# A change to a kernel

A Trainium2 kernel in raw Bass. Each change is traced through the code before it is run; then its result is given, and at the end why.

## The inputs

From the reference program:

~~~python
kernel_name = 'mk_rec_standalone_d1_rec_r8_17aa39'
~~~

The reference program's inputs, by name, type and shape:

~~~text
r_seq: int32 [512, 200]
L0_rec_emb_table: float32 [12500, 128]
L0_rec_s_w: float32 [128, 512]
L0_rec_s_b: float32 [512]
~~~

## The kernel

This version passes the check below. Parts that the changes do not touch are left out, as marked.

~~~python
from contextlib import ExitStack
# ... lines 2 to 7 stand in the diff
AX = mybir.AxisListType.X
P = 128
STEPS = 3
def capsule_routing(nc, r_seq, table, s_w, s_b, out):
    BATCH, SEQ = r_seq.shape
    ITEMS, D = table.shape
    K = s_w.shape[1] // D
    assert D == P and BATCH % P == 0 and s_b.shape[0] == K * D
    CHUNKS = BATCH // P
    SLOTS = 64
    HALVES = P // SLOTS
    TILES = P // HALVES
    PAIRS = TILES * HALVES
    COLS = PAIRS * K
    BLOCK = 8
    BLOCKS = TILES // BLOCK
    FILL = 4
# ... lines 25 to 27 left out
    GROUP = FILL * P
    GROUPS = -(-ITEMS // GROUP)
    STAGES = 8
# ... lines 31 to 81 stand in the diff
        slot_weight = sb("slot_weight", [P, HALVES, SLOTS])
        overflow = sb("overflow", [P, CHUNKS])
        overflow_any = sb("overflow_any", [P, 1])
        flag = sb("flag", [1, 1], I32)
# ... lines 86 to 91 stand in the diff
        newestT = sb("newestT", [P, P])
# ... lines 93 to 102 stand in the diff
        shifted = factor
        peak = sb("peak", [P, PAIRS])
        total = sb("total", [P, PAIRS])
        ratio = sb("ratio", [P, PAIRS])
# ... lines 107 to 120 stand in the diff
        bias_rep_ready = sem("bias_rep_ready")
        ones_ready = sem("ones_ready")
# ... lines 123 to 125 left out
        setup_out = sem("setup_out")
        slots_ready = sem("slots_ready")
        slotsT_ready = sem("slotsT_ready")
        index_ready = sem("index_ready")
# ... lines 130 to 136 stand in the diff
        caps_ps_ready = sem("caps_ps_ready")
        squares_ready = sem("squares_ready")
# ... lines 139 to 143 left out
        proj_ready = sem("proj_ready")
        logits_ready = sem("logits_ready")
        shifted_ready = sem("shifted_ready")
        expd_ready = sem("expd_ready")
        coef_ready = sem("coef_ready")
        match_in_ready = sem("match_in_ready")
        match_ready = sem("match_ready")
        match_shifted = sem("match_shifted")
        match_expd = sem("match_expd")
# ... lines 153 to 169 stand in the diff
        g_coef = coef[:, 0:HALF * K].rearrange("p (i k) -> p i k", k=K)
        g_exp = expd[:, 0:HALF * K].rearrange("p (i k) -> p i k", k=K)
        g_exponent = shifted[:, 0:HALF * K].rearrange("p (i k) -> p i k", k=K)
# ... lines 173 to 197 left out
        g_match_shifted = sem("g_match_shifted")
        g_match_expd = sem("g_match_expd")
# ... lines 200 to 206 stand in the diff
        def wanted(engine):
# ... lines 208 to 223 stand in the diff
            sp.dma_start(seq[:, :, :], r_seq.rearrange("(c p) s -> p c s", p=P)).then_inc(seq_in, 16)
            sp.dma_start(w[:, :], s_w).then_inc(params_in, 16)
            sp.dma_start(bias_row, s_b.unsqueeze(0)).then_inc(params_in, 16)
# ... lines 227 to 230 left out
            for g in range(GROUPS):
                parts, s = group_parts(g), g % STAGES
                if g >= STAGES:
                    sp.wait_ge(trans_full, fill_at[("table", g - STAGES)] + 1)
                sp.dma_start(stage[0:parts, s * GROUP:(s + 1) * GROUP],
                             table[g * GROUP:g * GROUP + parts * FILL, :].rearrange("(p j) d -> p (j d)", j=FILL)
                             ).then_inc(table_in[s], 16)
            for m in range(CHUNKS * STORES):
# ... lines 239 to 254 stand in the diff
            nc.gpsimd.memset(weight[:, :, :, :], 0.0).then_inc(zeroed, 1)
# ... lines 256 to 275 stand in the diff
                nc.gpsimd.indirect_dma_start(
                    out=newest[:, :], out_offset=None, in_=table,
                    in_offset=bass.IndirectOffsetOnAxis(ap=newest_index[:, c:c + 1], axis=0)
# ... lines 279 to 290 left out
        def _(act):
            def fill_out(n):
                act.wait_ge(trans_full, n + 1)
                f = fills[n]
                src = trans[n % 2]
# ... lines 296 to 311 stand in the diff
                nc.scalar.activation(expd[:, :], shifted[:, :], ACT.Exp).then_inc(match_expd, 1)
            act.wait_ge(wT_ps_ready, 1)
            nc.scalar.copy(wT[:, :], score[0][:, :]).then_inc(setup_out, 1)
            act.wait_ge(bias_ps_ready, 1)
# ... lines 316 to 336 stand in the diff
                    nc.scalar.activation(squares[:, :], caps_ps[:, :], ACT.Square).then_inc(squares_ready, 1)
                    act.wait_ge(norm_ready, v + 1)
                    nc.scalar.activation(length[:, :], norm[:, :], ACT.Ln, bias=tiny[:, 0:1]).then_inc(ln_ready, 1)
                    act.wait_ge(ln_ready, v + 1)
                    nc.scalar.activation(length[:, :], length[:, :], ACT.Exp, scale=0.5).then_inc(length_ready, 1)
                    if c >= 1:
                        for _ in range(GAPS[2 * i]):
                            score_out(c - 1, next(gap))
# ... lines 345 to 351 stand in the diff
                                nc.scalar.activation(expd[:, :], shifted[:, :], ACT.Exp).then_inc(expd_ready, 1)
# ... lines 353 to 357 left out
            with wanted(act):
                main_path_over(act)
                with act.Fori(0, BATCH) as n:
                    act.wait_ge(g_trans_ready, n + 1)
                    nc.scalar.copy(g_rowsT, trans[0][:, 0:HALF * P]).then_inc(g_rowsT_ready, 1)
                    for i in range(STEPS):
                        act.wait_ge(g_acc_ready, n * STEPS + (i + 1))
                        nc.scalar.copy(sums[:, 0:K], acc[:, 0:K]).then_inc(g_sums_ready, 1)
                        act.wait_ge(g_caps_ps_ready, n * STEPS + (i + 1))
                        nc.scalar.activation(squares[:, 0:K], caps_ps[:, 0:K], ACT.Square).then_inc(g_squares_ready, 1)
                        act.wait_ge(g_norm_ready, n * STEPS + (i + 1))
                        nc.scalar.activation(length[:, 0:K], norm[:, 0:K], ACT.Ln, bias=tiny[:, 0:1]
                                             ).then_inc(g_ln_ready, 1)
                        act.wait_ge(g_ln_ready, n * STEPS + (i + 1))
                        nc.scalar.activation(length[:, 0:K], length[:, 0:K], ACT.Exp, scale=0.5
                                             ).then_inc(g_length_ready, 1)
                        if i < STEPS - 1:
                            act.wait_ge(g_proj_ps_ready, n * (STEPS - 1) + (i + 1))
                            nc.scalar.copy(proj[:, 0:K], acc[:, 8:8 + K]).then_inc(g_proj_ready, 1)
                            act.wait_ge(g_shifted_ready, n * (STEPS - 1) + (i + 1))
                            nc.scalar.activation(g_exp, g_exponent, ACT.Exp).then_inc(g_expd_ready, 1)
                    act.wait_ge(g_match_shifted, n + 1)
                    nc.scalar.activation(expd[:, 0:K], shifted[:, 0:K], ACT.Exp).then_inc(g_match_expd, 1)
# ... lines 381 to 389 stand in the diff
            steps = [0]
            def then(ins):
                steps[0] += 1
                ins.then_inc(dve_done, 1)
                dve.wait_ge(dve_done, steps[0])
            def prepare(c):
# ... lines 396 to 401 left out
                nc.vector.tensor_copy(newest_index[:, c:c + 1], eff[:, SEQ - 1:SEQ]).then_inc(newest_index_ready, 1)
# ... lines 403 to 412 left out
                for h in range(HALVES):
# ... lines 414 to 416 left out
                    last = nc.vector.tensor_single_scalar(slot_weight[:, h, 1:SLOTS], top[:, 1:SLOTS], 0.0, ALU.is_ge)
                last.then_inc(slots_ready, 1)
# ... lines 419 to 421 left out
                for h in range(HALVES):
                    here = slice(h * SLOTS, (h + 1) * SLOTS)
                    last = nc.vector.tensor_copy(index[here, c, :], lists[here, h * TILES:(h + 1) * TILES])
                last.then_inc(index_ready, 1)
                for h in range(HALVES):
                    here = slice(h * SLOTS, (h + 1) * SLOTS)
# ... lines 428 to 433 stand in the diff
                                            1.0 / K).then_inc(weight_ready, 1)
            def squash(dst, v):
# ... lines 436 to 439 left out
                then(nc.vector.reciprocal(factor[:, :], factor[:, :]))
                then(nc.vector.tensor_tensor(factor[:, :], norm[:, :], factor[:, :], ALU.mult))
# ... lines 442 to 457 stand in the diff
                    elif i < STEPS - 1:
                        then(squash(caps, v))
                        nc.vector.tensor_tensor(caps_sum[:, :], caps_sum[:, :], caps[:, :], ALU.add
                                                ).then_inc(caps_ready, 1)
# ... lines 462 to 498 stand in the diff
                def settle(ins):
                    setup[0] += 1
                    ins.then_inc(g_setup_done, 1)
# ... lines 502 to 507 stand in the diff
                for c in range(CHUNKS):
                    settle(nc.vector.tensor_copy(raw, seq[:, c, :]))
# ... lines 510 to 512 left out
                    nc.vector.tensor_scalar(eff, eff, 0.0, float(ITEMS - 1), ALU.max, ALU.min).then_inc(g_listed, 1)
                    dve.wait_ge(g_listed_ps, c + 1)
                    for i, count in enumerate((P, REST)):
                        nc.vector.tensor_copy(g_index[0:count, i, c * P:(c + 1) * P],
                                              lists[0:count, i * P:(i + 1) * P])
                        last = nc.vector.tensor_copy(g_named[0:count, i, c * P:(c + 1) * P],
                                                     lists[0:count, (2 + i) * P:(3 + i) * P])
                    last.then_inc(g_lists_read, 1)
                    dve.wait_ge(g_lists_read, c + 1)
                with dve.Fori(0, BATCH) as n:
                    done = [0]
# ... lines 524 to 577 left out
                nc.vector.tensor_copy(total[:, 0:1], total[:, 0:1]).then_inc(g_final_ready, 1)
        @block.tensor
        def _(pe):
# ... lines 581 to 587 stand in the diff
                    for j in range(FILL):
                        at = (g % STAGES) * GROUP + j * D
# ... lines 590 to 599 stand in the diff
                if c >= 1:
                    pe.wait_ge(weight_ready, c)
                nc.tensor.transpose(lists[:, 0:P], slot_index[:, :, :].rearrange("p h s -> p (h s)"), ident[:, :])
                nc.tensor.transpose(lists[:, P:2 * P], slot_weight[:, :, :].rearrange("p h s -> p (h s)"), ident[:, :])
                nc.tensor.matmul(lists[0:1, 2 * P:3 * P], counts[:, 0:1], ident[:, :], start=True, stop=True
                                 ).then_inc(slotsT_ready, 1)
            def score_unit(c, j):
                u = c * UNITS + j
# ... lines 608 to 620 stand in the diff
            for k in range(K):
                last = nc.tensor.transpose(score[0][:, k * P:(k + 1) * P], w[:, k * D:(k + 1) * D], ident[:, :])
            last.then_inc(wT_ps_ready, 1)
            nc.tensor.matmul(score[1][:, :], ones[0:1, :], bias_row, start=True, stop=True
                             ).then_inc(bias_ps_ready, 1)
# ... lines 626 to 685 stand in the diff
                        for _ in range(GAPS[2 * i]):
                            score_unit(c - 1, next(gap))
# ... lines 688 to 715 stand in the diff
                main_path_over(pe)
                for c in range(CHUNKS):
# ... lines 718 to 720 left out
                    for i, part in enumerate((slice(0, P), slice(P, SEQ))):
                        count = part.stop - part.start
                        nc.tensor.transpose(lists[0:count, i * P:(i + 1) * P], eff[:, part], ident[:, :])
                        last = nc.tensor.transpose(lists[0:count, (2 + i) * P:(3 + i) * P], is_masked[:, part],
                                                   ident[:, :])
                    last.then_inc(g_listed_ps, 1)
                with pe.Fori(0, BATCH) as n:
                    pe.wait_ge(g_gathered, n * (16 * HALF) + 16 * HALF)
                    for i in range(HALF):
                        last = nc.tensor.transpose(trans[0][:, i * P:(i + 1) * P], g_rows[:, i * D:(i + 1) * D],
# ... lines 731 to 793 left out
~~~

## The check

Each version is built for the chip and then run in the instruction-level simulator with its race detector on. The run must end, and the outputs must be finite and agree with the reference within bounds. A version can fail by a data race, a semaphore race, a deadlock, NaN or inf, wrong values, a read of memory that it has not written, or a refusal by the build. The simulator fills memory that was never written with NaN and refuses most reads of bytes that still belong to an earlier tile.

## Change 1, to the kernel above

~~~diff
--- before.py
+++ after.py
@@ -2,6 +2,8 @@
 import concourse.bass as bass
 from concourse import mybir
 F32 = mybir.dt.float32
+F16 = mybir.dt.float16
+BF16 = mybir.dt.bfloat16
 I32 = mybir.dt.int32
 ALU = mybir.AluOpType
 ACT = mybir.ActivationFunctionType
@@ -31,51 +33,53 @@
     UNIT = 500
     UNITS = ITEMS // UNIT
     assert UNITS * UNIT == ITEMS
-    STORE = 5
+    STORE = 1
     STORES = UNITS // STORE
+    SLOTS_OUT = 5
+    PARTS = 2
+    PEAKS = 5
     GAPS = [7, 4, 6, 4, 4]
     assert sum(GAPS) == UNITS and STORES * STORE == UNITS
     def group_parts(g):
         return min(GROUP, ITEMS - g * GROUP) // FILL
     assert all(group_parts(g) * FILL == min(GROUP, ITEMS - g * GROUP) for g in range(GROUPS))
-    def table_fills(block):
-        lead = GROUPS - 3 * BLOCKS
-        return range(0, 4 + lead) if block < 0 else range(
-            min(GROUPS, 4 + lead + 3 * block), min(GROUPS, 4 + lead + 3 * (block + 1)))
-    fills = [("table", g) for g in table_fills(-1)]
-    for c in range(CHUNKS):
-        for blk in range(BLOCKS):
-            fills += [("items", c, blk * (BLOCK // FILL) + q) for q in range(BLOCK // FILL)]
-            if c == 0:
-                fills += [("table", g) for g in table_fills(blk)]
+    fills = [("table", g) for g in range(GROUPS)]
+    fills += [("items", c, q) for c in range(CHUNKS) for q in range(TILES // FILL)]
     fill_at = {f: n for n, f in enumerate(fills)}
-    assert len(fills) == GROUPS + CHUNKS * TILES // FILL
-    last_table_fill = fill_at[("table", GROUPS - 1)]
+    reader = ["act" if f[0] == "table" or f[2] % 2 == 0 else "dve" for f in fills]
+    def reads(engine, n):
+        return reader[:n + 1].count(engine)
     ctx = ExitStack()
     with ctx:
         def sb(name, shape, dt=F32):
             return ctx.enter_context(nc.sbuf_tensor(name, shape, dt))
-        def bank(name):
-            return ctx.enter_context(nc.psum_tensor(name, [P, 512], F32))
+        def bank(name, banks=1):
+            return ctx.enter_context(nc.psum_tensor(name, [P, banks * 512], F32))
         def sem(name):
             return ctx.enter_context(nc.semaphore(name))
         tableT = sb("tableT", [P, ITEMS])
-        rows = [sb(f"rows{i}", [P, TILES * D]) for i in range(2)]
-        rowsT = sb("rowsT", [P, TILES * P])
-        outst = sb("outst", [P, 2, STORE * UNIT])
-        stage = rows[1]
+        rows = sb("rows", [P, TILES * D])
+        split = sb("split", [P, TILES, PARTS, D], F16)
+        splitT = sb("splitT", [P, TILES, PARTS, P], F16)
+        outst = sb("outst", [P, SLOTS_OUT, STORE * UNIT])
+        stage = split[:, :, :, :].rearrange("p t i d -> p (t i d)").bitcast(F32)
         w = sb("w", [P, K * D])
         wT = sb("wT", [P, K * D])
         bias_col = sb("bias_col", [P, K])
         bias_all = sb("bias_all", [P, K * D])
         bias_rep = sb("bias_rep", [P, K, P])
+        ident16 = sb("ident16", [P, P], F16)
+        table_peak = sb("table_peak", [P, PEAKS + 1])
+        scale_row = sb("scale_row", [1, 4], I32)
+        scale = sb("scale", [P, 2])
         row0 = sb("row0", [P, 1])
         masked_u = sb("masked_u", [1, K * D])
         ident = sb("ident", [P, P])
         ones = sb("ones", [P, P])
         tiny = sb("tiny", [P, 1])
         seq = sb("seq", [P, CHUNKS, SEQ], I32)
-        raw, eff, is_masked, is_last, keys = (outst[:, 0, i * SEQ:(i + 1) * SEQ] for i in range(5))
+        scratch = outst[:, :, :].rearrange("p m n -> p (m n)")
+        raw, eff, is_masked, is_last, keys = (scratch[:, i * SEQ:(i + 1) * SEQ] for i in range(5))
         top = sb("top", [P, 1 + SLOTS])
         counts = sb("counts", [P, 2])
         slot_index = sb("slot_index", [P, HALVES, SLOTS])
@@ -86,6 +90,7 @@
         index = sb("index", [P, CHUNKS, TILES], I32)
         weight = sb("weight", [P, CHUNKS, TILES, HALVES])
         weight_k = sb("weight_k", [P, CHUNKS, PAIRS])
+        weight_kb = sb("weight_kb", [P, CHUNKS, PAIRS], BF16)
         masked_k = sb("masked_k", [1, CHUNKS, PAIRS])
         newest_index = sb("newest_index", [P, CHUNKS], I32)
         newest = sb("newest", [P, D])
@@ -93,10 +98,14 @@
         sums = sb("sums", [P, COLS])
         squares = sb("squares", [P, COLS])
         bias_row = squares[0:1, :]
-        coef = sb("coef", [P, COLS])
+        coef_parts = sb("coef_parts", [P, 2, COLS])
+        coef = coef_parts[:, 0, :]
+        coef_low = sb("coef_low", [P, COLS], BF16)
         caps = sb("caps", [P, COLS])
         caps_sum = sb("caps_sum", [P, COLS])
-        proj = sb("proj", [P, COLS])
+        proj_parts = sb("proj_parts", [P, 2, COLS])
+        proj = proj_parts[:, 0, :]
+        proj_low = sb("proj_low", [P, COLS], BF16)
         length = squares
         expd = squares
         factor = sb("factor", [P, COLS])
@@ -107,14 +116,25 @@
         final = [sb(f"final{i}", [P, P]) for i in range(2)]
         trans = [bank("trans0"), bank("trans1")]
         score = [bank("score0"), bank("score1")]
-        acc = bank("acc")
+        acc = bank("acc", 2)
         caps_ps = bank("caps_ps")
         norm = bank("norm")
-        lists = bank("lists")
+        lists = norm
         seq_in = sem("seq_in")
         params_in = sem("params_in")
         table_in = [sem(f"table_in{i}") for i in range(STAGES)]
-        gathered = [sem(f"gathered{i}") for i in range(2 * BLOCKS)]
+        gathered = [sem(f"gathered{i}") for i in range(BLOCKS)]
+        ident16_ready = sem("ident16_ready")
+        table_peak_ready = sem("table_peak_ready")
+        table_peak_ps_ready = sem("table_peak_ps_ready")
+        scale_row_ready = sem("scale_row_ready")
+        scale_ps_ready = sem("scale_ps_ready")
+        scale_ready = sem("scale_ready")
+        w_scaled = sem("w_scaled")
+        high_ready = sem("high_ready")
+        low_ready = sem("low_ready")
+        newestT_ready = sem("newestT_ready")
+        proj_copied = sem("proj_copied")
         newest_in = sem("newest_in")
         ident_ready = sem("ident_ready")
         zeroed = sem("zeroed")
@@ -130,7 +150,7 @@
         newest_index_ready = sem("newest_index_ready")
         weight_ready = sem("weight_ready")
         trans_full = sem("trans_full")
-        trans_read = sem("trans_read")
+        trans_read = {"act": sem("trans_read_act"), "dve": sem("trans_read_dve")}
         newestT_ps_ready = sem("newestT_ps_ready")
         acc_ready = sem("acc_ready")
         sums_ready = sem("sums_ready")
@@ -153,17 +173,18 @@
         final_ready = sem("final_ready")
         score_ready = sem("score_ready")
         score_read = sem("score_read")
-        stored = [sem("stored0"), sem("stored1")]
+        stored = [sem(f"stored{i}") for i in range(SLOTS_OUT)]
         overflow_ready = sem("overflow_ready")
         overflow_ps_ready = sem("overflow_ps_ready")
         flag_ready = sem("flag_ready")
         dve_done = sem("dve_done")
         HALF = 2
         REST = SEQ - P
-        g_index = rowsT[:, 0:HALF * BATCH].bitcast(I32).rearrange("p (i n) -> p i n", i=HALF)
-        g_named = rowsT[:, HALF * BATCH:2 * HALF * BATCH].rearrange("p (i n) -> p i n", i=HALF)
-        g_final = rowsT[:, 2 * HALF * BATCH:(2 * HALF + 1) * BATCH]
-        g_rows, g_rowsT = rows[0][:, 0:HALF * D], rows[0][:, HALF * D:2 * HALF * D]
+        words = splitT[:, :, :, :].rearrange("p t i d -> p (t i d)").bitcast(F32)
+        g_index = words[:, 0:HALF * BATCH].bitcast(I32).rearrange("p (i n) -> p i n", i=HALF)
+        g_named = words[:, HALF * BATCH:2 * HALF * BATCH].rearrange("p (i n) -> p i n", i=HALF)
+        g_final = words[:, 2 * HALF * BATCH:(2 * HALF + 1) * BATCH]
+        g_rows, g_rowsT = rows[:, 0:HALF * D], rows[:, HALF * D:2 * HALF * D]
         g_live = peak[:, 0:HALF]
         g_index_now = index[:, 0, 0:HALF]
         g_named_now = ratio[:, 64:64 + HALF]
@@ -200,7 +221,7 @@
         g_final_ready = sem("g_final_ready")
         g_score_ready = sem("g_score_ready")
         g_score_read = sem("g_score_read")
-        g_stored = [sem("g_stored0"), sem("g_stored1")]
+        g_stored = [sem(f"g_stored{i}") for i in range(SLOTS_OUT)]
         g_setup_done = sem("g_setup_done")
         g_dve_done = sem("g_dve_done")
         G_STEPS = 31
@@ -208,16 +229,23 @@
             engine.wait_ge(flag_ready, 1)
             return engine.If(engine.value_load(flag[0:1, 0:1], min_val=0, max_val=1) != 0)
         def main_path_over(engine):
-            for i in range(2):
-                engine.wait_ge(stored[i], 16 * (CHUNKS * STORES // 2))
+            for i in range(SLOTS_OUT):
+                engine.wait_ge(stored[i], 16 * (CHUNKS * STORES // SLOTS_OUT))
         def by_k(t, k):
-            return t[:, :].rearrange("p (n k) -> p n k", k=K)[:, :, k]
-        def tile_cols(t, n):
-            return t[:, n * HALVES * K:(n + 1) * HALVES * K]
+            return t.rearrange("p (n k) -> p n k", k=K)[:, :, k]
         def each_k(t):
-            return t[:, :].rearrange("p (n k) -> p n k", k=K)
+            return t.rearrange("p (n k) -> p n k", k=K)
         def over_k(t):
             return t.unsqueeze(2).to_broadcast([P, PAIRS, K])
+        def top_half(t):
+            return t.bitcast(BF16).rearrange("... (n two) -> ... n two", two=2)[..., 1]
+        HK = HALVES * K
+        acc_parts = acc[:, :].rearrange("p (t i c) -> p t i c", i=2, c=HK)
+        acc_sides = acc[:, :].rearrange("p (t i c) -> p t c i", i=2, c=HK)
+        def by_tile(t):
+            return t.rearrange("p (t c) -> p t c", c=HK)
+        rows_by_tile = rows[:, :].rearrange("p (t d) -> p t d", d=D)
+        assert BLOCK // FILL == 2
         block = ctx.enter_context(nc.Block())
         @block.sync
         def _(sp):
@@ -239,16 +267,16 @@
                 c, part = divmod(m, STORES)
                 sp.wait_ge(score_read, (m + 1) * STORE)
                 sp.dma_start(out[c * P:(c + 1) * P, part * STORE * UNIT:(part + 1) * STORE * UNIT],
-                             outst[:, m % 2, :]).then_inc(stored[m % 2], 16)
+                             outst[:, m % SLOTS_OUT, :]).then_inc(stored[m % SLOTS_OUT], 16)
             main_path_over(sp)
             with wanted(sp):
                 for m in range(CHUNKS * STORES):
                     c, part = divmod(m, STORES)
                     sp.wait_ge(g_score_read, (m + 1) * STORE)
                     sp.dma_start(out[c * P:(c + 1) * P, part * STORE * UNIT:(part + 1) * STORE * UNIT],
-                                 outst[:, m % 2, :]).then_inc(g_stored[m % 2], 16)
-                for i in range(2):
-                    sp.wait_ge(g_stored[i], 16 * (CHUNKS * STORES // 2))
+                                 outst[:, m % SLOTS_OUT, :]).then_inc(g_stored[m % SLOTS_OUT], 16)
+                for i in range(SLOTS_OUT):
+                    sp.wait_ge(g_stored[i], 16 * (CHUNKS * STORES // SLOTS_OUT))
         @block.gpsimd
         def _(pool):
             nc.gpsimd.memset(ident[:, :], 0.0).then_inc(zeroed, 1)
@@ -256,20 +284,21 @@
             pool.wait_ge(zeroed, 1)
             nc.gpsimd.affine_select(out=ident[:, :], in_=ident[:, :], compare_op=ALU.not_equal, fill=1.0, base=0,
                                     pattern=[[-1, P]], channel_multiplier=1).then_inc(ident_ready, 1)
+            pool.wait_ge(ident_ready, 1)
+            nc.gpsimd.tensor_copy(ident16[:, :], ident[:, :]).then_inc(ident16_ready, 1)
             pool.wait_ge(params_in, 64)
             nc.gpsimd.tensor_copy(bias_rep[:, :, :], bias_col[:, :].unsqueeze(2).to_broadcast([P, K, P])
                                   ).then_inc(bias_rep_ready, 1)
             for c in range(CHUNKS):
                 pool.wait_ge(index_ready, c + 1)
-                if c == 1:
-                    pool.wait_ge(trans_full, last_table_fill + 1)
-                if c >= 2:
-                    pool.wait_ge(acc_ready, STEPS * (c - 1))
                 for t in range(TILES):
+                    if c >= 1 and t % BLOCK == 0:
+                        pool.wait_ge(high_ready, (c - 1) * BLOCKS + t // BLOCK + 1)
+                        pool.wait_ge(low_ready, (c - 1) * BLOCKS + t // BLOCK + 1)
                     nc.gpsimd.indirect_dma_start(
-                        out=rows[c % 2][:, t * D:(t + 1) * D], out_offset=None, in_=table,
+                        out=rows[:, t * D:(t + 1) * D], out_offset=None, in_=table,
                         in_offset=bass.IndirectOffsetOnAxis(ap=index[:, c, t:t + 1], axis=0)
-                    ).then_inc(gathered[(c % 2) * BLOCKS + t // BLOCK], 16)
+                    ).then_inc(gathered[t // BLOCK], 16)
                 pool.wait_ge(newest_index_ready, c + 1)
                 if c >= 1:
                     pool.wait_ge(newestT_ps_ready, c)
@@ -296,16 +325,17 @@
                 if f[0] == "table":
                     m = FILL * group_parts(f[1])
                     nc.scalar.copy(tableT[:, f[1] * GROUP:f[1] * GROUP + m].rearrange("d (p j) -> d j p", j=FILL),
-                                   src[:, 0:m].rearrange("d (j p) -> d j p", j=FILL)).then_inc(trans_read, 1)
+                                   src[:, 0:m].rearrange("d (j p) -> d j p", j=FILL)).then_inc(trans_read["act"], 1)
                 else:
-                    nc.scalar.copy(rowsT[:, f[2] * FILL * P:(f[2] + 1) * FILL * P], src[:, :]).then_inc(trans_read, 1)
+                    nc.scalar.copy(splitT[:, f[2] * FILL:(f[2] + 1) * FILL, :, :].rearrange("p t i s -> p (t i s)"),
+                                   src[:, :].bitcast(F16)).then_inc(trans_read["act"], 1)
             def score_out(c, j):
                 u = c * UNITS + j
                 m = u // STORE
                 act.wait_ge(score_ready, u + 1)
-                if j % STORE == 0 and m >= 2:
-                    act.wait_ge(stored[m % 2], 16 * (m // 2))
-                nc.scalar.copy(outst[:, m % 2, (j % STORE) * UNIT:(j % STORE + 1) * UNIT],
+                if j % STORE == 0 and m >= SLOTS_OUT:
+                    act.wait_ge(stored[m % SLOTS_OUT], 16 * (m // SLOTS_OUT))
+                nc.scalar.copy(outst[:, m % SLOTS_OUT, (j % STORE) * UNIT:(j % STORE + 1) * UNIT],
                                score[u % 2][:, 0:UNIT]).then_inc(score_read, 1)
             def exp_match(c):
                 act.wait_ge(match_shifted, c + 1)
@@ -316,21 +346,28 @@
             nc.scalar.copy(bias_all[:, :], score[1][:, :]).then_inc(setup_out, 1)
             act.wait_ge(masked_ps_ready, 1)
             nc.scalar.copy(masked_u[:, :], norm[0:1, :]).then_inc(setup_out, 1)
-            n = 0
+            for g in range(GROUPS):
+                fill_out(g)
+            act.wait_ge(scale_ready, 1)
             for c in range(CHUNKS):
-                until = fill_at[("items", c, TILES // FILL - 1)] if c else last_table_fill
-                first = n
-                while n <= max(until, fill_at[("items", c, TILES // FILL - 1)]):
-                    fill_out(n)
-                    n += 1
-                    if c >= 1 and n == first + 2:
+                for blk in range(BLOCKS):
+                    act.wait_ge(gathered[blk], 16 * BLOCK * (c + 1))
+                    if c >= 1 and blk == 0:
+                        act.wait_ge(acc_ready, STEPS * c)
+                    here = slice(blk * BLOCK, (blk + 1) * BLOCK)
+                    nc.scalar.activation(split[:, here, 0, :], rows_by_tile[:, here, :], ACT.Copy, scale=scale[:, 0:1]
+                                         ).then_inc(high_ready, 1)
+                    if c >= 1 and blk == 1:
                         exp_match(c - 1)
+                    if blk >= 1:
+                        fill_out(fill_at[("items", c, (blk - 1) * BLOCK // FILL)])
+                fill_out(fill_at[("items", c, (BLOCKS - 1) * BLOCK // FILL)])
                 gap = iter(range(UNITS))
                 for i in range(STEPS):
                     v = c * STEPS + i
-                    act.wait_ge(acc_ready, v + 1)
-                    m = PAIRS if i == 0 else COLS
-                    nc.scalar.copy(sums[:, 0:m], acc[:, 0:m]).then_inc(sums_ready, 1)
+                    if i == 0:
+                        act.wait_ge(acc_ready, v + 1)
+                        nc.scalar.copy(sums[:, 0:PAIRS], acc[:, 0:PAIRS]).then_inc(sums_ready, 1)
                     act.wait_ge(caps_ps_ready, v + 1)
                     if c >= 1 and i == 0:
                         act.wait_ge(final_ready, c)
@@ -345,7 +382,7 @@
                     if i < STEPS - 1:
                         v = c * (STEPS - 1) + i
                         act.wait_ge(proj_ps_ready, v + 1)
-                        nc.scalar.copy(proj[:, :], acc[:, :]).then_inc(proj_ready, 1)
+                        nc.scalar.copy(proj, acc[:, 0:COLS]).then_inc(proj_copied, 1)
                         for x in range(GAPS[2 * i + 1]):
                             if x == 1:
                                 act.wait_ge(shifted_ready, v + 1)
@@ -381,9 +418,9 @@
                 for u in range(CHUNKS * UNITS):
                     m = u // STORE
                     act.wait_ge(g_score_ready, u + 1)
-                    if u % STORE == 0 and m >= 2:
-                        act.wait_ge(g_stored[m % 2], 16 * (m // 2))
-                    nc.scalar.copy(outst[:, m % 2, (u % STORE) * UNIT:(u % STORE + 1) * UNIT],
+                    if u % STORE == 0 and m >= SLOTS_OUT:
+                        act.wait_ge(g_stored[m % SLOTS_OUT], 16 * (m // SLOTS_OUT))
+                    nc.scalar.copy(outst[:, m % SLOTS_OUT, (u % STORE) * UNIT:(u % STORE + 1) * UNIT],
                                    score[u % 2][:, 0:UNIT]).then_inc(g_score_read, 1)
         @block.vector
         def _(dve):
@@ -428,6 +465,7 @@
                     last = nc.vector.tensor_copy(weight[here, c, :, h],
                                                  lists[here, P + h * TILES:P + (h + 1) * TILES])
                 then(last)
+                nc.vector.tensor_scalar_mul(weight_kb[:, c, :], weight[:, c, :, :].rearrange("p t h -> p (t h)"), 1.0 / K)
                 nc.vector.tensor_scalar_mul(weight_k[:, c, :], weight[:, c, :, :].rearrange("p t h -> p (t h)"), 1.0 / K)
                 nc.vector.tensor_scalar_mul(masked_k[0:1, c, :].rearrange("p (t h) -> p h t", h=HALVES),
                                             lists[0:1, 2 * P:3 * P].rearrange("p (h t) -> p h t", h=HALVES),
@@ -442,16 +480,81 @@
                 return nc.vector.tensor_tensor(dst[:, :], caps_ps[:, :], factor[:, :], ALU.mult)
             def shift(src):
                 then(nc.vector.reduce_max(peak[:, :], each_k(src), axis=AX))
-                return nc.vector.tensor_tensor(each_k(shifted), each_k(src), over_k(peak[:, :]), ALU.subtract)
+                return nc.vector.tensor_tensor(each_k(shifted[:, :]), each_k(src), over_k(peak[:, :]), ALU.subtract)
+            def cut(parts, low):
+                then(nc.vector.tensor_tensor(parts[:, 1, :], parts[:, 0, :], top_half(parts[:, 0, :]), ALU.subtract))
+                return nc.vector.tensor_tensor(low[:, :], parts[:, 1, :], top_half(parts[:, 1, :]), ALU.subtract)
+            def table_peak_of(m):
+                size = ITEMS // PEAKS
+                last_group = min(GROUPS - 1, ((m + 1) * size - 1) // GROUP)
+                dve.wait_ge(trans_read["act"], reads("act", fill_at[("table", last_group)]))
+                return nc.vector.tensor_reduce(out=table_peak[:, m:m + 1], in_=tableT[:, m * size:(m + 1) * size],
+                                               axis=AX, op=ALU.max, apply_absolute_value=True)
             nc.vector.memset(tiny[:, :], TINY)
             nc.vector.memset(ones[:, :], 1.0).then_inc(ones_ready, 1)
             dve.wait_ge(seq_in, 16)
             for c in range(CHUNKS):
                 prepare(c)
+                table_peak_of(c)
+            then(table_peak_of(CHUNKS))
+            nc.vector.reduce_max(table_peak[:, PEAKS:PEAKS + 1], table_peak[:, 0:PEAKS], axis=AX
+                                 ).then_inc(table_peak_ready, 1)
+            dve.wait_ge(table_peak_ps_ready, 1)
+            then(nc.vector.reduce_max(scale_row[0:1, 2:3].bitcast(F32), caps_ps[0:1, 0:P], axis=AX))
+            then(nc.vector.tensor_single_scalar(scale_row[0:1, 2:3], scale_row[0:1, 2:3], 23, ALU.logical_shift_right))
+            then(nc.vector.tensor_scalar_max(scale_row[0:1, 3:4], scale_row[0:1, 2:3], 64.0))
+            nc.vector.tensor_scalar(scale_row[0:1, 0:1], scale_row[0:1, 3:4], -1.0, 268.0, ALU.mult, ALU.add)
+            then(nc.vector.tensor_scalar_add(scale_row[0:1, 1:2], scale_row[0:1, 3:4], -14.0))
+            nc.vector.tensor_single_scalar(scale_row[0:1, 0:2], scale_row[0:1, 0:2], 23, ALU.logical_shift_left
+                                           ).then_inc(scale_row_ready, 1)
+            dve.wait_ge(scale_ps_ready, 1)
+            then(nc.vector.tensor_copy(scale[:, :], caps_ps[:, P:P + 2]))
+            dve.wait_ge(setup_out, 3)
+            nc.vector.tensor_scalar(w[:, :], w[:, :], scale[:, 1:2], None, ALU.mult).then_inc(scale_ready, 1)
+            nc.vector.tensor_scalar(wT[:, :], wT[:, :], scale[:, 1:2], None, ALU.mult).then_inc(w_scaled, 1)
             nc.vector.reduce_max(overflow_any[:, :], overflow[:, :], axis=AX).then_inc(overflow_ready, 1)
+            def attend(c):
+                dve.wait_ge(match_ready, c + 1)
+                shift(norm[:, :]).then_inc(match_shifted, 1)
+                dve.wait_ge(match_expd, c + 1)
+                nc.vector.reduce_sum(total[:, :], each_k(expd[:, :]), axis=AX)
+                then(nc.vector.tensor_tensor(factor[:, :], expd[:, :], caps[:, :], ALU.mult))
+                nc.vector.reciprocal(ratio[:, :], total[:, :])
+                then(nc.vector.reduce_sum(peak[:, :], each_k(factor[:, :]), axis=AX))
+                if c >= 2:
+                    dve.wait_ge(score_ready, (c - 1) * UNITS)
+                nc.vector.tensor_tensor(final[c % 2][:, :].rearrange("e (h t) -> e h t", h=HALVES),
+                                        peak[:, :].rearrange("e (t h) -> e h t", h=HALVES),
+                                        ratio[:, :].rearrange("e (t h) -> e h t", h=HALVES), ALU.mult
+                                        ).then_inc(final_ready, 1)
+            def fill_out(n):
+                q = fills[n][2]
+                dve.wait_ge(trans_full, n + 1)
+                nc.vector.tensor_copy(splitT[:, q * FILL:(q + 1) * FILL, :, :].rearrange("p t i s -> p (t i s)"),
+                                      trans[n % 2][:, :].bitcast(F16)).then_inc(trans_read["dve"], 1)
             for c in range(CHUNKS):
+                for blk in range(BLOCKS):
+                    dve.wait_ge(high_ready, c * BLOCKS + blk + 1)
+                    here = slice(blk * BLOCK, (blk + 1) * BLOCK)
+                    nc.vector.scalar_tensor_tensor(split[:, here, 1, :], rows_by_tile[:, here, :], scale[:, 0:1],
+                                                   split[:, here, 0, :], ALU.mult, ALU.subtract
+                                                   ).then_inc(low_ready, 1)
+                    if c >= 1 and blk == 0:
+                        attend(c - 1)
+                    if blk >= 1:
+                        fill_out(fill_at[("items", c, (blk - 1) * BLOCK // FILL + 1)])
+                fill_out(fill_at[("items", c, (BLOCKS - 1) * BLOCK // FILL + 1)])
+                dve.wait_ge(newestT_ps_ready, c + 1)
+                nc.vector.tensor_copy(newestT[:, :].rearrange("d (t h) -> d h t", h=HALVES),
+                                      lists[:, 0:P].rearrange("d (h t) -> d h t", h=HALVES)).then_inc(newestT_ready, 1)
+                if c == 0:
+                    dve.wait_ge(overflow_ps_ready, 1)
+                    nc.vector.tensor_scalar_min(flag[:, :], lists[0:1, P:P + 1], 1.0).then_inc(flag_ready, 1)
                 for i in range(STEPS):
                     v = c * STEPS + i
+                    if i > 0:
+                        dve.wait_ge(acc_ready, v + 1)
+                        nc.vector.reduce_sum(by_tile(sums[:, :]), acc_sides, axis=AX).then_inc(sums_ready, 1)
                     dve.wait_ge(norm_ready, v + 1)
                     if i == 0:
                         squash(caps_sum, v).then_inc(caps_ready, 1)
@@ -462,37 +565,23 @@
                     else:
                         then(squash(caps, v))
                     if i < STEPS - 1:
-                        dve.wait_ge(logits_ready, c * (STEPS - 1) + i + 1)
-                        shift(caps_ps).then_inc(shifted_ready, 1)
-                        dve.wait_ge(expd_ready, c * (STEPS - 1) + i + 1)
-                        then(nc.vector.reduce_sum(total[:, :], each_k(expd), axis=AX))
+                        x = c * (STEPS - 1) + i + 1
+                        dve.wait_ge(proj_copied, x)
+                        cut(proj_parts, proj_low).then_inc(proj_ready, 1)
+                        dve.wait_ge(logits_ready, x)
+                        then(nc.vector.reduce_sum(by_tile(shifted[:, :]), acc_sides, axis=AX))
+                        then(nc.vector.tensor_tensor(shifted[:, :], shifted[:, :], caps_ps[:, :], ALU.add))
+                        shift(shifted[:, :]).then_inc(shifted_ready, 1)
+                        dve.wait_ge(expd_ready, x)
+                        then(nc.vector.reduce_sum(total[:, :], each_k(expd[:, :]), axis=AX))
                         then(nc.vector.reciprocal(ratio[:, :], total[:, :]))
                         then(nc.vector.tensor_tensor(ratio[:, :], ratio[:, :],
                                                      weight[:, c, :, :].rearrange("p t h -> p (t h)"), ALU.mult))
-                        nc.vector.tensor_tensor(each_k(coef), each_k(expd), over_k(ratio[:, :]), ALU.mult
-                                                ).then_inc(coef_ready, 1)
-                dve.wait_ge(newestT_ps_ready, c + 1)
-                if c == 0:
-                    dve.wait_ge(overflow_ps_ready, 1)
-                then(nc.vector.tensor_copy(newestT[:, :].rearrange("d (t h) -> d h t", h=HALVES),
-                                           lists[:, 3 * P:4 * P].rearrange("d (h t) -> d h t", h=HALVES)))
-                if c == 0:
-                    nc.vector.tensor_scalar_min(flag[:, :], lists[0:1, 0:1], 1.0).then_inc(flag_ready, 1)
-                nc.vector.tensor_tensor(each_k(factor), each_k(caps), over_k(newestT[:, :]), ALU.mult
+                        then(nc.vector.tensor_tensor(each_k(coef), each_k(expd[:, :]), over_k(ratio[:, :]), ALU.mult))
+                        cut(coef_parts, coef_low).then_inc(coef_ready, 1)
+                nc.vector.tensor_tensor(each_k(factor[:, :]), each_k(caps[:, :]), over_k(newestT[:, :]), ALU.mult
                                         ).then_inc(match_in_ready, 1)
-                dve.wait_ge(match_ready, c + 1)
-                shift(norm).then_inc(match_shifted, 1)
-                dve.wait_ge(match_expd, c + 1)
-                nc.vector.reduce_sum(total[:, :], each_k(expd), axis=AX)
-                then(nc.vector.tensor_tensor(factor[:, :], expd[:, :], caps[:, :], ALU.mult))
-                nc.vector.reciprocal(ratio[:, :], total[:, :])
-                then(nc.vector.reduce_sum(peak[:, :], each_k(factor), axis=AX))
-                if c >= 2:
-                    dve.wait_ge(score_ready, (c - 1) * UNITS)
-                nc.vector.tensor_tensor(final[c % 2][:, :].rearrange("e (h t) -> e h t", h=HALVES),
-                                        peak[:, :].rearrange("e (t h) -> e h t", h=HALVES),
-                                        ratio[:, :].rearrange("e (t h) -> e h t", h=HALVES), ALU.mult
-                                        ).then_inc(final_ready, 1)
+            attend(CHUNKS - 1)
             with wanted(dve):
                 main_path_over(dve)
                 setup = [0]
@@ -502,6 +591,8 @@
                     dve.wait_ge(g_setup_done, setup[0])
                 nc.vector.memset(g_live, 0.0)
                 nc.vector.memset(g_index, 0)
+                nc.vector.tensor_scalar(w[:, :], w[:, :], scale[:, 0:1], None, ALU.mult)
+                nc.vector.tensor_scalar(wT[:, :], wT[:, :], scale[:, 0:1], None, ALU.mult)
                 settle(nc.vector.memset(g_named, 1.0))
                 nc.vector.memset(g_live[:, 0:1], 1.0)
                 settle(nc.vector.memset(g_live[0:REST, 1:2], 1.0))
@@ -581,7 +672,7 @@
             def fill(n):
                 f = fills[n]
                 if n >= 2:
-                    pe.wait_ge(trans_read, n - 1)
+                    pe.wait_ge(trans_read[reader[n - 2]], reads(reader[n - 2], n - 2))
                 if f[0] == "table":
                     g, parts = f[1], group_parts(f[1])
                     pe.wait_ge(table_in[g % STAGES], 16 * (g // STAGES + 1))
@@ -590,10 +681,10 @@
                         last = nc.tensor.transpose(trans[n % 2][:, j * parts:(j + 1) * parts],
                                                    stage[0:parts, at:at + D], ident[0:parts, 0:parts])
                 else:
-                    for j in range(FILL):
-                        t = f[2] * FILL + j
-                        last = nc.tensor.transpose(trans[n % 2][:, j * P:(j + 1) * P],
-                                                   rows[f[1] % 2][:, t * D:(t + 1) * D], ident[:, :])
+                    dst = trans[n % 2][:, :].bitcast(F16)
+                    for j in range(FILL * PARTS):
+                        last = nc.tensor.transpose(dst[:, j * P:(j + 1) * P],
+                                                   split[:, f[2] * FILL + j // PARTS, j % PARTS, :], ident16[:, :])
                 last.then_inc(trans_full, 1)
             def slots_back(c):
                 pe.wait_ge(slots_ready, c + 1)
@@ -608,13 +699,20 @@
                 if j == 0:
                     pe.wait_ge(final_ready, c + 1)
                 if u == 0:
-                    pe.wait_ge(trans_read, last_table_fill + 1)
+                    pe.wait_ge(trans_read["act"], GROUPS)
                 if u >= 2:
                     pe.wait_ge(score_read, u - 1)
                 nc.tensor.matmul(score[u % 2][:, 0:UNIT], final[c % 2][:, :], tableT[:, j * UNIT:(j + 1) * UNIT],
                                  start=True, stop=True).then_inc(score_ready, 1)
-            def tile(t, c):
-                return rows[c % 2][:, t * D:(t + 1) * D]
+            def tile_products(lhs, parts, low):
+                for t in range(TILES):
+                    here = slice(t * HK, (t + 1) * HK)
+                    two = top_half(parts[:, :, here])
+                    nc.tensor.matmul(acc_parts[:, t, :, :], lhs[:, t, 0, :], two, start=True, stop=False)
+                    nc.tensor.matmul(acc_parts[:, t, :, :], lhs[:, t, 1, :], two, start=False, stop=False)
+                    last = nc.tensor.matmul(acc_parts[:, t, 1, :], lhs[:, t, 0, :], low[:, here],
+                                            start=False, stop=True)
+                return last
             pe.wait_ge(ident_ready, 1)
             pe.wait_ge(params_in, 64)
             pe.wait_ge(ones_ready, 1)
@@ -626,60 +724,69 @@
             nc.tensor.matmul(norm[0:1, :], row0[:, 0:1], w[:, :], start=True, stop=False)
             nc.tensor.matmul(norm[0:1, :], ones[0:1, 0:1], bias_row, start=False, stop=True
                              ).then_inc(masked_ps_ready, 1)
+            pe.wait_ge(setup_out, 3)
             slots_back(0)
-            n = 0
-            for _ in table_fills(-1):
-                fill(n)
-                n += 1
+            for g in range(GROUPS):
+                fill(g)
+                if g % 7 == 5 and g // 7 < CHUNKS - 1:
+                    slots_back(g // 7 + 1)
+            pe.wait_ge(table_peak_ready, 1)
+            nc.tensor.matmul(caps_ps[0:1, 0:P], table_peak[:, PEAKS:PEAKS + 1], ident[:, :], start=True, stop=True
+                             ).then_inc(table_peak_ps_ready, 1)
+            pe.wait_ge(scale_row_ready, 1)
+            nc.tensor.matmul(caps_ps[:, P:P + 2], ones[0:1, :], scale_row[0:1, 0:2].bitcast(F32), start=True, stop=True
+                             ).then_inc(scale_ps_ready, 1)
             for c in range(CHUNKS):
                 pe.wait_ge(weight_ready, c + 1)
+                if c == 0:
+                    pe.wait_ge(ident16_ready, 1)
                 for blk in range(BLOCKS):
-                    pe.wait_ge(gathered[(c % 2) * BLOCKS + blk], 16 * BLOCK * (c // 2 + 1))
+                    pe.wait_ge(high_ready, c * BLOCKS + blk + 1)
+                    pe.wait_ge(low_ready, c * BLOCKS + blk + 1)
                     for t in range(blk * BLOCK, (blk + 1) * BLOCK):
-                        last = nc.tensor.matmul(acc[:, t * HALVES:(t + 1) * HALVES], tile(t, c),
-                                                weight_k[:, c, t * HALVES:(t + 1) * HALVES], start=True, stop=True)
+                        cols = slice(t * HALVES, (t + 1) * HALVES)
+                        for part in range(PARTS):
+                            last = nc.tensor.matmul(acc[:, cols], split[:, t, part, :], weight_kb[:, c, cols],
+                                                    start=(part == 0), stop=(part == PARTS - 1))
                     if blk == BLOCKS - 1:
                         last.then_inc(acc_ready, 1)
-                    for _ in range(BLOCK // FILL):
-                        fill(n)
-                        n += 1
-                    if c == 0:
-                        if blk < CHUNKS - 1:
-                            slots_back(blk + 1)
-                        for _ in table_fills(blk):
-                            fill(n)
-                            n += 1
+                    for q in range(blk * BLOCK // FILL, (blk + 1) * BLOCK // FILL):
+                        fill(fill_at[("items", c, q)])
+                    if c >= 1 and blk == 0:
+                        pe.wait_ge(match_in_ready, c)
+                        nc.tensor.matmul(norm[:, :], ones[:, :], factor[:, :], start=True, stop=True
+                                         ).then_inc(match_ready, 1)
                 pe.wait_ge(newest_in, 16 * (c + 1))
                 if c == 0:
                     pe.wait_ge(weight_ready, CHUNKS)
-                nc.tensor.transpose(lists[:, 3 * P:4 * P], newest[:, :], ident[:, :]).then_inc(newestT_ps_ready, 1)
+                else:
+                    pe.wait_ge(match_shifted, c)
                 if c == 0:
                     pe.wait_ge(overflow_ready, 1)
-                    nc.tensor.matmul(lists[0:1, 0:1], ones[:, 0:1], overflow_any[:, 0:1], start=True, stop=True
+                    nc.tensor.matmul(lists[0:1, P:P + 1], ones[:, 0:1], overflow_any[:, 0:1], start=True, stop=True
                                      ).then_inc(overflow_ps_ready, 1)
+                nc.tensor.transpose(lists[:, 0:P], newest[:, :], ident[:, :]).then_inc(newestT_ps_ready, 1)
                 gap = iter(range(UNITS))
                 for i in range(STEPS):
                     v = c * STEPS + i
                     if i > 0:
                         pe.wait_ge(coef_ready, c * (STEPS - 1) + i)
-                        for t in range(TILES):
-                            last = nc.tensor.matmul(tile_cols(acc, t), tile(t, c), tile_cols(coef, t),
-                                                    start=True, stop=True)
-                        last.then_inc(acc_ready, 1)
+                        tile_products(split, coef_parts, coef_low).then_inc(acc_ready, 1)
                     pe.wait_ge(sums_ready, v + 1)
                     if c == 0 and i == 0:
-                        pe.wait_ge(setup_out, 3)
+                        pe.wait_ge(w_scaled, 1)
                     for k in range(K):
-                        dst, wk = by_k(caps_ps, k), slice(k * D, (k + 1) * D)
-                        nc.tensor.matmul(dst, w[:, wk], sums[:, 0:PAIRS] if i == 0 else by_k(sums, k),
+                        dst, wk = by_k(caps_ps[:, :], k), slice(k * D, (k + 1) * D)
+                        nc.tensor.matmul(dst, w[:, wk], sums[:, 0:PAIRS] if i == 0 else by_k(sums[:, :], k),
                                          start=True, stop=False)
                         nc.tensor.matmul(dst, bias_all[:, wk], weight_k[:, c, :] if i == 0 else by_k(coef, k),
                                          start=False, stop=False)
                         last = nc.tensor.matmul(dst, masked_u[0:1, wk], masked_k[0:1, c, :], start=False, stop=True)
                     last.then_inc(caps_ps_ready, 1)
                     pe.wait_ge(squares_ready, v + 1)
-                    if c >= 1 and i == 0:
-                        pe.wait_ge(match_shifted, c)
+                    if i == 0:
+                        pe.wait_ge(newestT_ready, c + 1)
+                        pe.wait_ge(flag_ready, 1)
                     nc.tensor.matmul(norm[:, :], ones[:, :], squares[:, :], start=True, stop=True
                                      ).then_inc(norm_ready, 1)
                     if c >= 1:
@@ -688,28 +795,26 @@
                     if i < STEPS - 1:
                         pe.wait_ge(caps_ready, c * (STEPS - 1) + i + 1)
                         for k in range(K):
-                            last = nc.tensor.matmul(by_k(acc, k), wT[:, k * D:(k + 1) * D], by_k(caps_sum, k),
+                            last = nc.tensor.matmul(by_k(acc[:, 0:COLS], k), wT[:, k * D:(k + 1) * D],
+                                                    by_k(caps_sum[:, :], k),
                                                     start=True, stop=True)
                         last.then_inc(proj_ps_ready, 1)
                         if c == 0 and i == 0:
                             pe.wait_ge(bias_rep_ready, 1)
                         for k in range(K):
-                            nc.tensor.matmul(by_k(caps_ps, k), bias_rep[:, k, :], by_k(caps_sum, k),
-                                             start=(k == 0), stop=False, skip_group_check=True)
+                            nc.tensor.matmul(by_k(caps_ps[:, :], k), bias_rep[:, k, :], by_k(caps_sum[:, :], k),
+                                             start=True, stop=True)
                         pe.wait_ge(proj_ready, c * (STEPS - 1) + i + 1)
                         if i == 0:
-                            pe.wait_ge(trans_read, fill_at[("items", c, TILES // FILL - 1)] + 1)
-                        for t in range(TILES):
-                            last = nc.tensor.matmul(tile_cols(caps_ps, t), rowsT[:, t * P:(t + 1) * P],
-                                                    tile_cols(proj, t), start=False, stop=(t == TILES - 1),
-                                                    skip_group_check=True)
-                        last.then_inc(logits_ready, 1)
+                            for engine, done in trans_read.items():
+                                pe.wait_ge(done, reads(engine, fill_at[("items", c, TILES // FILL - 1)]))
+                        tile_products(splitT, proj_parts, proj_low).then_inc(logits_ready, 1)
                         if c >= 1:
                             for _ in range(GAPS[2 * i + 1]):
                                 score_unit(c - 1, next(gap))
-                pe.wait_ge(match_in_ready, c + 1)
-                nc.tensor.matmul(norm[:, :], ones[:, :], factor[:, :], start=True, stop=True
-                                 ).then_inc(match_ready, 1)
+            pe.wait_ge(match_in_ready, CHUNKS)
+            nc.tensor.matmul(norm[:, :], ones[:, :], factor[:, :], start=True, stop=True
+                             ).then_inc(match_ready, 1)
             for j in range(UNITS):
                 score_unit(CHUNKS - 1, j)
             with wanted(pe):
~~~

### Trace

**Step 1. Hunks in order.**
- Types: F16 and BF16 appear.
- Constants: STORE 5→1, SLOTS_OUT=5, PARTS=2, PEAKS=5. All table fills now precede item fills; `reader` and `reads` split `trans_read` between ACT and DVE.
- Memory: one `rows`, fp16 `split` and `splitT`, `outst` with 5 slots, `stage` over `split`, 2-bank `acc`, `lists = norm`, `coef_parts`/`proj_parts` plus bf16 lows, `weight_kb`, `ident16`, scale tiles, new semaphores.
- SP: stores rotate over 5 slots.
- Pool: `ident16`; gathers wait on `high_ready` and `low_ready`.
- ACT: fp16 high halves, even fills, sums only at i=0, `proj_copied`.
- DVE: table peak, scale, low halves, odd fills, `cut`, sums, `attend` moved into the next chunk.
- PE: fp16 transposes, `tile_products`, match moved to blk 0 of the next chunk.

**Step 2. Sizes.** GAPS sum to 25, so ITEMS is 12500 and GROUPS is 25 (24*512=12288, rest 212, 53 parts). K*D fills a 512-column `norm`, so K=4, COLS=512, HK=8, TILES=64, BLOCKS=8. `table_peak_of(c)` for CHUNKS+1 calls with PEAKS=5 fits CHUNKS=4. PSUM: 2+2+2+1+1 = 8 banks, exactly full. SBUF change: `outst` −10000, `coef_parts` and `proj_parts` +4096, two lows +2048, `weight_kb` +1024, `ident16` 256, small tiles 48: about −2500 bytes. The three 32 KiB buffers remain three. No growth.

**Step 3. Does the table phase deadlock?** PE does `slots_back(0)`, then fills, with `slots_back` 1, 2, 3 at g=5, 12, 19. DVE peaks need last groups 4, 9, 14, 19, 24 (for example 2499//512=4). DVE's `table_peak_of(0)` needs fills 0..4, all issued before PE blocks at g=5. Peaks 1 and 2 need 9 and 14, before 12 and 19. Peak 3 needs fill 19, issued before `slots_back(3)`, which itself needs only `prepare(3)` after peak 2. No cycle.

**Step 4. `lists = norm`.** The masked row in `norm` is read by ACT; `pe.wait_ge(setup_out, 3)` precedes `slots_back(0)`. Later slot transposes wait for `weight_ready`. `newestT` goes to columns 0:P after `weight_ready` CHUNKS (c=0) or `match_shifted` c, and the norm matmul waits for `newestT_ready` and `flag_ready`. The match matmul at blk 0 follows `match_in_ready`, which DVE raises after reading `norm`. Every main-path writer is ordered after the previous reader.

**Step 5. Scale arithmetic.** With biased exponent e, the fields are 268−e and e−14, i.e. 2^(141−e) and 2^(e−141). The peak becomes less than 2^15, inside fp16. The products of the two is 1. `w` and `wT` are multiplied by the inverse after `setup_out` 3, so the unscaled `masked_u` is already made and PE's earlier reads of `w` are complete. PE waits `w_scaled`. Scaled sums times scaled `w` cancel; so do `splitT` and `proj`. The unbracketed write of `scale_row[0:1, 0:1]` is followed by a `then` on the next op of the strict FIFO queue before the shift reads both. Whether the integer 23 is encoded as a raw pattern is the builder's matter; the page on DVE state says bit-mode immediates are raw patterns. This remains a small risk.

**Step 6. `split`, aliased by `stage`.** ACT's first high write follows `fill_out(24)`, which waits `trans_full` 25, so all stage reads are over. For c>=1, ACT waits `acc_ready` 3c, the last product reading `split`. The low write waits `high_ready`. All 64 tiles are written in both parts before PE's `low_ready` and `high_ready` waits.

**Step 7. `rows` with one buffer.** Pool at c=1, t=0 waits both semaphores at 1, at t=56 at 8; c=3, t=56 waits 24. Those are the only main-path readers. `gathered[blk]` reaches 128(c+1), and no later chunk can add before ACT has passed its wait. No semaphore race.

**Step 8. Fills.** Item n = 25+16c+q. PE waits on `reader[n - 2]`: n=25 waits act 24, n=26 waits act 25, n=27 waits ACT's q=0, n=41 waits q=14. The parities keep one engine per bank. ACT reads q = 0,2,..,14 and DVE 1,3,..,15, matching PE's order. Eight 128-column fp16 transposes are 2048 bytes, one bank, with even aligned runs, as the PSUM page requires for 2-byte transposes. Reads are allowed at any dtype.

**Step 9. Can match and fills lock?** At c=1: PE does blk 0, fills q0 and q1 (needing q14, q15 of chunk 0), then match. DVE after low 0 attends and waits `match_expd`. ACT does high 0, high 1, then `exp_match(0)`, then q0. High 1 needs only gathers released by chunk 0. PE's match does not need ACT's q0. The ring is open. `attend(2)` waits 25 scores, finished in chunk 1.

**Step 10. Accumulation.** In `tile_products`, tile t occupies 16 columns: t=0..31 in the first bank, 32..63 in the second; none straddles. The first matmul clears and writes 16 columns, the second adds to 16, the third adds to 8. Tile t+1's start clears bits only after t is complete; the data stays. Does the smaller stop upset a group check? The Trainium skill's account of PSUM gives `last_mm` no effect on the chip; a builder check of this shape is not printed. The bias matmuls now use start and stop per k and are no longer added to, so they need no surviving bits.

**Step 11. Operands.** `top_half` picks the high halfword, shape [P,2,8], matching `acc_parts[:, t, :, :]`. Stationary fp16 meets moving bf16, both 2-byte; the skill states no refusal of that pair. `acc_sides` is one PSUM input, output [P,64,8]. `shifted` + `caps_ps` has one PSUM input. The residuals leave about 22 bits of the table and three bf16 pieces of the coefficient, ample.

**Step 12. Acc and small buffers.** ACT copies `acc[:, 0:COLS]`, DVE cuts, and only then does PE pass `proj_ready` and overwrite `acc`. DVE reads logits before `coef_ready`. `sums` at i>0 is written after `acc_ready`, after PE's earlier use. `squares` at i=0 waits `final_ready` c. `proj_parts` is rewritten after `logits_ready` of the former step.

**Step 13. Stores.** 100 stores, 20 per slot; slot m waits 16*(m//5), one DMA outstanding per semaphore. The `prepare` scratch lies in `outst`, and ACT has passed `scale_ready`, after every `prepare`. Slot use is safe.

**Step 14. Fallback.** `w` and `wT` are scaled back by `scale[:, 0:1]`. Lines 524 to 577 and 731 to 793 are left out, so their use of `lists` against `norm` is undecided and carries no weight.

**Step 15. Weighing.** No printed line leads to a fault. The riskiest new access is the high write into `split` over old chunk data; `act.wait_ge(acc_ready, STEPS * c)` closes it. Residual doubt lies in builder acceptance of mixed 16-bit matmuls and the partial stop. The forecast is a pass.

Verdict before the run: it passes the check (chance of passing: 76 in 100).

### Result

The version passed the check.

## Why change 1 passed

A near version failed with a data race:

~~~text
PsumBankConflict: PSUM bank conflict (core 0): DVE READ(norm) and the earlier PE WRITE(norm) both use PSUM bank 7, partitions 0-31, and nothing orders them: the earlier instruction is PE instruction #379 and engine DVE is only synchronized with PE instructions through #378.
Prior Instruction I-4005 :  PE Matmult wait:S[overflow_ready]>=1 out=[dt.float32@norm_set+128:[[512, 1], [1, 1]]] in=[dt.float32@overflow_any_set:[[1, 128], [1, 1]], dt.float32@ones_set:[[128, 128], [1, 1]]] start_tensor_calc=True stop_tensor_calc=True tile_size=(128, 32) tile_position=(0, 0)  update:S[overflow_ps_ready]++1
[cut]
~~~

From that version to this one:

~~~diff
--- before.py
+++ after.py
@@ -762,9 +762,9 @@
                 else:
                     pe.wait_ge(match_shifted, c)
-                nc.tensor.transpose(lists[:, 0:P], newest[:, :], ident[:, :]).then_inc(newestT_ps_ready, 1)
                 if c == 0:
                     pe.wait_ge(overflow_ready, 1)
                     nc.tensor.matmul(lists[0:1, P:P + 1], ones[:, 0:1], overflow_any[:, 0:1], start=True, stop=True
                                      ).then_inc(overflow_ps_ready, 1)
+                nc.tensor.transpose(lists[:, 0:P], newest[:, :], ident[:, :]).then_inc(newestT_ps_ready, 1)
                 gap = iter(range(UNITS))
                 for i in range(STEPS):
~~~

The easiest place to break was the order around the overflow sum (`lists[0:1, P:P + 1]`) and the transposed newest rows (`lists[:, 0:P]`). They shared one PSUM bank before the change as well, in the old `lists`, but there DVE waited for `overflow_ps_ready` before the `newestT` copy. DVE reads that bank after only `dve.wait_ge(newestT_ps_ready, c + 1)`; its `overflow_ps_ready` wait comes after that copy.

In this version the overflow matmul is issued before the transpose that raises `newestT_ps_ready`. The TensorE page says matmuls start and complete in program order, so that semaphore covers both writes.

The near version issued the transpose first. Its message names PE #379, the matmul that waits on `overflow_ready` and writes `norm_set+128`, against a DVE read of `norm`, with DVE synchronized only through #378. The reader is not printed; it is likely the `newestT` copy, and #378 likely the transpose. Columns 0 to 127 and column 128 do not overlap, but the PSUM page and the checker both judge by bank and partitions: partitions 0-31 of bank 7.

The other direction is closed too. The next PE write to `norm` waits for `newestT_ready` and `flag_ready`. In later chunks `pe.wait_ge(match_shifted, c)` holds the transpose until DVE has finished with the match result.

On a chip. No chip run of this version is shown, and a pass in the simulator leaves that open.

The trace in hindsight. The forecast was right. Step 4 came closest: it found the waits that hold later writers of `norm`. It checked writers against earlier readers only, and never tested the DVE copy against the overflow matmul beside the transpose, so the order that decides the near version went unexamined.

Step 6 is false in "All 64 tiles are written in both parts before PE's low_ready and high_ready waits": each pair of waits covers one block of 8 tiles, tiles 0 to 7 for the first.

The pass settles the doubts in steps 10 and 11 (the 8-column stop, fp16 with bf16) and the integer shift by 23 in step 5. Step 14 left the fallback open, since lines are left out.

To carry over. When a wait, a read or a write on a shared PSUM bank is moved, check each reader's wait against every write to that bank and quadrant issued nearby, disjoint columns included: unless such a PE write itself waits for the reader, the read must be ordered after it, for instance by a wait on a semaphore raised by the last such PE write, or a later one.
